# A change to a kernel

A Trainium2 kernel in Tile. Each change is traced through the code before it is run; then its result is given, and at the end why.

## The inputs

From the reference program:

~~~python
kernel_name = 'mk_adj_resnorm_d2_adj_512_871908'
def setup_inputs(seed: int = 0):
    np.random.seed(seed)
    _w = jnp.asarray
    def _rec_inputs():
        import jax
        import jax.numpy as jnp
        _gk = jax.random.key(seed)
        x = -0.001547 + 1.001 * jax.random.normal(jax.random.fold_in(_gk, 1), (128, 128, 512), jnp.float32)
        _a = jax.random.bernoulli(jax.random.fold_in(_gk, 2), 0.0625, (128, 128))
        _a = jnp.logical_or(_a, jnp.swapaxes(_a, -1, -2))
        _a = jnp.logical_or(_a, jnp.eye(128, dtype=bool))
        _af = _a.astype(jnp.float32)
        _af = _af * jax.random.uniform(jax.random.fold_in(_gk, 3), (128, 128), jnp.float32, 0.05, 0.237401)
        adj = _af
        return x, adj
    x, adj = _rec_inputs()
    def _L0_gnn_setup():
        import jax, jax.numpy as jnp
        import numpy as np
        key = jax.random.key(seed)
        k1, k2, k3, k4 = jax.random.split(key, 4)
        B, D, N = (4, 128, 512)
        scale = 1.0 / np.sqrt(2 * D)
        x = jax.random.normal(k1, (B, D, N), dtype=jnp.float32)
        W1 = jax.random.normal(k2, (D, D), dtype=jnp.float32) * scale
        W2 = jax.random.normal(k3, (D, D), dtype=jnp.float32) * scale
        b = jax.random.normal(k4, (D,), dtype=jnp.float32) * scale
        return {'x': x, 'W1': W1, 'W2': W2, 'b': b}
    _L0_gnn_all = _L0_gnn_setup()
    _L0_gnn_in = {k: v for k, v in _L0_gnn_all.items() if k in ('b', )}
    del _L0_gnn_all
    def _L1_gnn_setup():
        import jax, jax.numpy as jnp
        import numpy as np
        B, N, D, H = (16, 1025, 512, 8)
        LN_EPS = 1e-05
        def _make_mask(key, n):
            n_proto = n - 1
            adj = jax.random.bernoulli(key, 0.03, (n_proto, n_proto)).astype(jnp.float32)
            adj = jnp.clip(adj + adj.T + jnp.eye(n_proto, dtype=jnp.float32), 0.0, 1.0)
            mask = jnp.zeros((n, n), dtype=jnp.float32)
            mask = mask.at[0, :].set(1.0).at[:, 0].set(1.0)
            mask = mask.at[1:, 1:].set(adj)
            return mask
        key = jax.random.key(seed)
        ks = jax.random.split(key, 7)
        s = 1.0 / np.sqrt(D)
        return {'x': jax.random.normal(ks[0], (B, N, D), dtype=jnp.float32), 'w_qkv': jax.random.uniform(ks[1], (D, 3 * D), dtype=jnp.float32, minval=-s, maxval=s), 'w_proj': jax.random.uniform(ks[2], (D, D), dtype=jnp.float32, minval=-s, maxval=s), 'b_proj': jnp.zeros((D,), dtype=jnp.float32), 'ln_gamma': jnp.ones((D,), dtype=jnp.float32), 'ln_beta': jnp.zeros((D,), dtype=jnp.float32), 'attn_mask': _make_mask(ks[3], N)}
    _L1_gnn_all = _L1_gnn_setup()
    _L1_gnn_in = {k: v for k, v in _L1_gnn_all.items() if k in ('w_qkv', 'w_proj', 'b_proj', 'ln_gamma', 'ln_beta', )}
    del _L1_gnn_all
    return {
        "x": x,
        "adj": adj,
        "L0_gnn_b": _L0_gnn_in["b"],
        "L1_gnn_w_qkv": _L1_gnn_in["w_qkv"],
        "L1_gnn_w_proj": _L1_gnn_in["w_proj"],
        "L1_gnn_b_proj": _L1_gnn_in["b_proj"],
        "L1_gnn_ln_gamma": _L1_gnn_in["ln_gamma"],
        "L1_gnn_ln_beta": _L1_gnn_in["ln_beta"],
    }
~~~

## The kernel

This version passes the check below.

~~~python
from contextlib import ExitStack
import concourse.bass as bass
import concourse.tile as tile
from concourse import mybir
from concourse.masks import make_identity
from concourse._compat import with_exitstack
FP = mybir.dt.float32
FR = mybir.dt.float32r
I32 = mybir.dt.int32
AF = mybir.ActivationFunctionType
ALU = mybir.AluOpType
AX = mybir.AxisListType
H = 8
EPS = 1e-5
MASKED = -1e30
HIGH = -4096
HALF = 4096.0
@with_exitstack
def tile_adj_resnorm_d2(
    ctx: ExitStack,
    tc: tile.TileContext,
    x: bass.AP,
    adj: bass.AP,
    b0: bass.AP,
    w_qkv: bass.AP,
    w_proj: bass.AP,
    b_proj: bass.AP,
    ln_gamma: bass.AP,
    ln_beta: bass.AP,
    out: bass.AP,
):
    nc = tc.nc
    B, T, D = x.shape
    P = 128
    assert T == P and D == 512 and B % 4 == 0
    G = 4
    NG = B // G
    KC = D // P
    HD = D // H
    HP = H // 2
    scale = HD ** -0.5
    const = ctx.enter_context(tc.tile_pool(name="const", bufs=1))
    xpool = ctx.enter_context(tc.tile_pool(name="xpool", bufs=7))
    group = ctx.enter_context(tc.tile_pool(name="group", bufs=1))
    work = ctx.enter_context(tc.tile_pool(name="work", bufs=2))
    small = ctx.enter_context(tc.tile_pool(name="small", bufs=4))
    dram = ctx.enter_context(tc.tile_pool(name="dram", bufs=16, space=bass.MemoryType.DRAM))
    ps_1 = ctx.enter_context(tc.tile_pool(name="ps_1", bufs=4, space=bass.MemoryType.PSUM))
    ps_2 = ctx.enter_context(tc.tile_pool(name="ps_2", bufs=2, space=bass.MemoryType.PSUM))
    xs, x1s, rms, pa, mv0s, pts, hs, forms = {}, {}, {}, {}, {}, {}, {}, {}
    pps, qkTs, vs, pscs, es, ppts, eTs = {}, {}, {}, {}, {}, {}, {}
    pavs, oTs, xbs, pos, os, mv1s, norms = {}, {}, {}, {}, {}, {}, {}
    def load_x(b):
        xt = xpool.tile([P, D], FP, tag="xt", name=f"xt_{b}")
        nc.sync.dma_start(xt, x[b])
        xs[b] = xt
    adj_sb = const.tile([P, P], FP, name="adj_sb")
    nc.scalar.dma_start(adj_sb, adj)
    b0_sb = const.tile([P, 1], FP, name="b0_sb")
    nc.scalar.dma_start(b0_sb, b0.rearrange("(p o) -> p o", o=1))
    ident = const.tile([P, P], FP, name="ident")
    make_identity(nc, ident)
    adjT_ps = ps_1.tile([P, P], FP, tag="ps1", name="adjT_ps")
    nc.tensor.transpose(adjT_ps, adj_sb, ident)
    adjT = const.tile([P, P], FP, name="adjT")
    nc.vector.tensor_copy(adjT, adjT_ps)
    mask = const.tile([P, P], FP, name="mask")
    nc.vector.tensor_scalar(mask, adj_sb, 0.0, MASKED, op0=ALU.is_equal, op1=ALU.mult)
    mask_b = mask[:, None, :].to_broadcast([P, H, P])
    w_h = const.tile([P, KC, 3 * D], FR, name="w_h")
    w_l = const.tile([P, KC, 3 * D], FR, name="w_l")
    w_d = const.tile([P, KC, 3 * D], FR, name="w_d")
    raws = {}
    def part(c):
        if c < KC:
            return w_qkv[c * P : (c + 1) * P, 2 * D :], lambda w: w[:, c, 2 * D :]
        n, k = divmod(c - KC, 2)
        cs = slice(k * D + n * P, k * D + (n + 1) * P)
        return w_qkv[:, cs].rearrange("(c p) f -> p c f", p=P), lambda w: w[:, :, cs]
    def load_w(c):
        raws[c] = work.tile([P, D], FP, tag="o", bufs=5, name=f"wraw_{c}")
        src, _ = part(c)
        nc.sync.dma_start(raws[c] if c < KC else raws[c].rearrange("p (c f) -> p c f", c=KC), src)
    def split_w(c):
        dst = part(c)[1]
        shape = (lambda t: t) if c < KC else lambda t: t.rearrange("p (c f) -> p c f", c=KC)
        raw = raws.pop(c)
        wh = work.tile([P, D], FP, tag="xh", name=f"wh_{c}")
        nc.vector.tensor_scalar(wh.bitcast(I32), raw.bitcast(I32), HIGH, None, op0=ALU.bitwise_and)
        nc.scalar.copy(dst(w_h), shape(wh))
        nc.vector.tensor_tensor(raw, raw, wh, op=ALU.subtract)
        nc.scalar.activation(dst(w_l), shape(raw), AF.Copy, scale=HALF)
        nc.vector.scalar_tensor_tensor(
            dst(w_d), shape(wh), -1.0 / HALF, shape(raw), op0=ALU.mult, op1=ALU.add,
        )
    wproj_sb = const.tile([P, KC, D], FP, name="wproj_sb")
    def row(vec):
        return bass.AP(tensor=vec.tensor, offset=vec.offset, ap=[[0, P], [1, D]])
    bproj_sb = const.tile([P, D], FP, name="bproj_sb")
    gamma_sb = const.tile([P, D], FP, name="gamma_sb")
    mhalf = const.tile([P, G], FP, name="mhalf")
    nc.vector.memset(mhalf, -0.5)
    nc.scalar.activation(mhalf, mhalf, AF.Copy)
    def load_rest():
        nc.sync.dma_start(wproj_sb, w_proj.rearrange("(c p) f -> p c f", p=P))
        nc.sync.dma_start(bproj_sb, row(b_proj))
        nc.sync.dma_start(gamma_sb, row(ln_gamma))
    def norm_of(mv, n, name):
        ve = small.tile([P, n], FP, tag=f"ve{n}", name=f"ve_{name}")
        nc.gpsimd.tensor_scalar(ve, mv[:, :, 1], EPS, None, op0=ALU.add)
        r = small.tile([P, n], FP, tag=f"rstd{n}", name=f"rstd_{name}")
        nc.gpsimd.tensor_tensor(r, ve, mhalf[:, :n], op=ALU.pow)
        return r
    def shift_of(mv, r, n, name):
        nm = small.tile([P, n], FP, tag=f"nm{n}", name=f"nm_{name}")
        nc.gpsimd.tensor_scalar(nm, mv[:, :, 0], -1.0, None, op0=ALU.mult)
        nc.gpsimd.tensor_tensor(nm, nm, r, op=ALU.mult)
        return nm
    def stats(mv, src, name):
        st = small.tile([P, 6], FP, tag="bnst", name=f"st_{name}")
        nc.vector.bn_stats(st, src)
        nc.vector.bn_aggr(mv, st)
    def conv(b):
        g, i = divmod(b, G)
        if i == 0:
            rms[g] = small.tile([P, G], FP, tag="rm", name=f"rm_{g}")
        pa[b] = ps_1.tile([P, D], FP, tag="ps1", name=f"pa_{b}")
        nc.tensor.matmul(pa[b], adjT, xs[b], start=True, stop=True)
    def conv_max(b):
        g, i = divmod(b, G)
        nc.vector.tensor_reduce(rms[g][:, i : i + 1], pa.pop(b), AX.X, ALU.max)
    def relu_0(b, n):
        g, i = divmod(b, G)
        r = rms[g][:, i : i + n]
        nc.gpsimd.tensor_scalar(r, r, b0_sb, 0.0, op0=ALU.add, op1=ALU.max)
        if i == 0:
            mv0s[g] = small.tile([P, G, 2], FP, tag="mv0", name=f"mv0_{g}")
    def add_0(b):
        g, i = divmod(b, G)
        nc.scalar.activation(xs[b], xs[b], AF.Identity, bias=rms[g][:, i : i + 1])
    def stats_0(b):
        g, i = divmod(b, G)
        stats(mv0s[g][:, i, :], xs[b], f"0_{b}")
    def rstd_0(b, n):
        g, i = divmod(b, G)
        mv = mv0s[g][:, i : i + n, :]
        rstd = norm_of(mv, n, f"0_{b}")
        nm = shift_of(mv, rstd, n, f"0_{b}")
        for k in range(n):
            norms[b + k, 0] = rstd[:, k : k + 1], nm[:, k : k + 1]
    def norm_0(b):
        rstd, nm = norms.pop((b, 0))
        nc.scalar.activation(xs[b], xs[b], AF.Identity, bias=nm, scale=rstd)
    def keep_0(b):
        x1s[b] = dram.tile([P, D], FP, tag="x1", name=f"x1_{b}")
        nc.sync.dma_start(x1s[b], xs[b])
    def transpose_x(b):
        g, i = divmod(b, G)
        pts[b] = ps_1.tile([P, KC, P], FP, tag="ps1", name=f"ptx_{b}")
        xt = xs[b]
        for c in range(KC):
            nc.tensor.transpose(pts[b][:, c, :], xt[:, c * P : (c + 1) * P], ident)
    def split_x(b):
        g, i = divmod(b, G)
        if i == 0:
            forms[g] = [
                group.tile([P, KC, G, P], FR, tag=f"x{n}", name=f"x{n}_{g}") for n in "hld"
            ]
        fh, fl, fd = (f[:, :, i, :] for f in forms[g])
        pt = pts.pop(b)
        xh = work.tile([P, KC, P], FP, tag="xh", name=f"xh_{b}")
        nc.vector.tensor_scalar(xh.bitcast(I32), pt.bitcast(I32), HIGH, None, op0=ALU.bitwise_and)
        hs[b] = fh, xh
        nc.vector.tensor_tensor(fl, pt, xh, op=ALU.subtract)
        nc.vector.scalar_tensor_tensor(
            fd, fl.bitcast(FP), -HALF, xh, op0=ALU.mult, op1=ALU.add,
        )
    def split_high(b):
        nc.scalar.copy(*hs.pop(b))
    def product(key, two, terms):
        if two:
            pp = ps_2.tile([P, 2, D], FP, tag="ps2", name=f"pp_{key}")
            pm, pd = pp[:, 0, :], pp[:, 1, :]
        else:
            pm = ps_1.tile([P, D], FP, tag="ps1", name=f"pm_{key}")
            pd = ps_1.tile([P, D], FP, tag="ps1", name=f"pd_{key}")
        for kc in range(KC):
            h, l, _ = terms(kc)
            nc.tensor.matmul(pm, *h, start=(kc == 0), stop=False)
            nc.tensor.matmul(pm, *l, start=False, stop=(kc == KC - 1))
        for kc in range(KC):
            nc.tensor.matmul(pd, *terms(kc)[2], start=(kc == 0), stop=(kc == KC - 1))
        pps[key] = pm, pd
    def dense(g, j):
        parts = [*zip(forms[g], (w_h, w_l, w_d))]
        if j < G:
            product((g, j), j % 2 == 0, lambda kc: [(f[:, kc, j, :], w[:, kc, 2 * D :]) for f, w in parts])
            return
        c, k = divmod(j - G, 2)
        cs = slice(k * D + c * P, k * D + (c + 1) * P)
        product(
            (g, j), j % 2 == 0,
            lambda kc: [(w[:, kc, cs], f[:, kc].rearrange("p g t -> p (g t)")) for f, w in parts],
        )
    def dense_to(g, j):
        if g not in vs:
            vs[g] = group.tile([P, G, D], FP, tag="v", bufs=2, name=f"v_{g}")
            qkTs[g] = group.tile([P, 2 * KC, G, P], FP, tag="qkT", name=f"qkT_{g}")
        if j < G:
            return vs[g][:, j, :]
        c, k = divmod(j - G, 2)
        return qkTs[g][:, k * KC + c].rearrange("p g t -> p (g t)")
    def dense_main(g, j):
        nc.scalar.activation(dense_to(g, j), pps[g, j][0], AF.Copy, scale=1.0 + 1.0 / HALF)
    def dense_rest(g, j):
        dst = dense_to(g, j)
        nc.vector.tensor_tensor(dst, dst, pps.pop((g, j))[1], op=ALU.add)
    def scores(b):
        g, i = divmod(b, G)
        qkT = qkTs[g]
        pscs[b] = psc = ps_2.tile([P, 2, HP, P], FP, tag="ps2", name=f"psc_{b}")
        for hp in range(HP):
            for s in range(2):
                hs = slice(s * HD, (s + 1) * HD)
                nc.tensor.matmul(
                    psc[:, s, hp, :], qkT[hs, hp, i, :], qkT[hs, KC + hp, i, :],
                    start=True, stop=True,
                )
    def masked(b):
        e = work.tile([P, H, P], FP, tag="e", bufs=4, name=f"e_{b}")
        nc.vector.scalar_tensor_tensor(
            e, pscs.pop(b).rearrange("p s a m -> p (s a) m"), scale, mask_b,
            op0=ALU.mult, op1=ALU.add,
        )
        es[b] = e
    def row_max(b):
        nmax = small.tile([P, H], FP, tag="nmax", name=f"nmax_{b}")
        nc.vector.tensor_reduce(nmax, es[b], AX.X, ALU.max, negate=True)
        es[b] = es[b], nmax
    def exps(b):
        e, nmax = es[b]
        sums = small.tile([P, H], FP, tag="sums", name=f"sums_{b}")
        for j in range(H):
            nc.scalar.activation(
                e[:, j, :], e[:, j, :], AF.Exp, bias=nmax[:, j : j + 1],
                accum_out=sums[:, j : j + 1],
            )
        es[b] = e, sums
    def weights(b):
        e, sums = es[b]
        nc.vector.reciprocal(sums, sums)
        nc.vector.tensor_tensor(e, e, sums[:, :, None].to_broadcast([P, H, P]), op=ALU.mult)
    def transpose_e(b):
        e, _ = es.pop(b)
        ppts[b] = ps_2.tile([P, H, P], FP, tag="ps2", name=f"ppt_{b}")
        for j in range(H):
            nc.tensor.transpose(ppts[b][:, j, :], e[:, j, :], ident)
    def weights_T(b):
        eTs[b] = work.tile([P, H, P], FP, tag="eT", bufs=1, name=f"eT_{b}")
        nc.scalar.copy(eTs[b], ppts.pop(b))
    def attend(b):
        g, i = divmod(b, G)
        eT = eTs.pop(b)
        pavs[b] = ps_1.tile([P, HP, P], FP, tag="ps1", name=f"pav_{b}")
        for hp in range(HP):
            for s in range(2):
                h = 2 * hp + s
                nc.tensor.matmul(
                    pavs[b][s * HD : (s + 1) * HD, hp, :], vs[g][:, i, h * HD : (h + 1) * HD],
                    eT[:, s * HP + hp, :], start=True, stop=True,
                )
    def heads(b):
        oTs[b] = work.tile([P, HP, P], FP, tag="oT", name=f"oT_{b}")
        nc.scalar.copy(oTs[b], pavs.pop(b))
    def residual(b):
        xbs[b] = work.tile([P, D], FP, tag="xb", bufs=4, name=f"xb_{b}")
        nc.sync.dma_start(xbs[b], x1s.pop(b))
    def residual_beta(b):
        nc.gpsimd.dma_start(xbs[b], row(ln_beta), accum_op=ALU.add)
    def project(b):
        oT = oTs.pop(b)
        pos[b] = ps_1.tile([P, D], FP, tag="ps1", name=f"po_{b}")
        for c in range(KC):
            nc.tensor.matmul(
                pos[b], oT[:, c, :], wproj_sb[:, c, :], start=(c == 0), stop=(c == KC - 1),
            )
    def projected(b):
        os[b] = work.tile([P, D], FP, tag="o", bufs=5, name=f"o_{b}")
        nc.vector.tensor_tensor(os[b], pos.pop(b), bproj_sb, op=ALU.add)
        if b < B - G:
            nc.gpsimd.dma_start(xbs[b], os[b], accum_op=ALU.add)
    def stats_1(b):
        mv1s[b] = small.tile([P, 1, 2], FP, tag="mv1", name=f"mv1_{b}")
        stats(mv1s[b][:, 0, :], os[b], f"1_{b}")
        norms[b, 1] = norm_of(mv1s[b], 1, f"1_{b}")
    def norm_1(b):
        o = os[b]
        if b >= B - G:
            nc.vector.tensor_tensor(xbs[b], xbs[b], o, op=ALU.add)
        nc.vector.scalar_tensor_tensor(
            o, o, mv1s.pop(b)[:, 0, 0:1], gamma_sb, op0=ALU.subtract, op1=ALU.mult,
        )
        nc.vector.scalar_tensor_tensor(
            o, o, norms.pop((b, 1)), xbs.pop(b), op0=ALU.mult, op1=ALU.add,
        )
    def stats_2(b):
        mv = small.tile([P, 1, 2], FP, tag="mv2", name=f"mv2_{b}")
        stats(mv[:, 0, :], os[b], f"2_{b}")
        rstd = norm_of(mv, 1, f"2_{b}")
        norms[b, 2] = rstd, shift_of(mv, rstd, 1, f"2_{b}")
    def norm_2(b):
        o = os.pop(b)
        rstd, nm = norms.pop((b, 2))
        nc.scalar.activation(o, o, AF.Identity, bias=nm, scale=rstd)
        nc.sync.dma_start(out[b], o)
    plan = []
    def at(place, f, *a):
        plan.append((place, len(plan), f, a))
    CHUNK, DENSE, STEP = 2.8, 33.9, 7.85
    PERIOD = DENSE + G * STEP
    def normed(b, u, v, w, z):
        at(u, stats_1, b)
        at(v, norm_1, b)
        at(w, stats_2, b)
        at(z, norm_2, b)
    def attention(g, t, step):
        for i in range(G):
            u = t + step * i
            now, last, nxt, far = (
                (lambda place, f, *a, k=k: at(u + place, f, (g + k) * G + i, *a))
                if 0 <= g + k < NG else (lambda *a: None)
                for k in (0, -1, 1, 2)
            )
            back = 4.45 - step if i else 0.0
            last(back, transpose_e)
            last(back + 1.1, weights_T)
            now(1.4 if i else 2.3, scores)
            now(2.6 if i else 3.4, masked)
            now(3.5, row_max)
            now(6.3, exps)
            if g >= 0:
                nxt(2.5 if i else 1.0, transpose_x)
                nxt(3.0 if i else 1.5, split_x)
                nxt(4.6, split_high)
            if g >= 0:
                far(-20.0, load_x)
                far((1.3, 2.9, 2.9, 4.9)[i], conv)
                far((2.2, 3.8, 3.8, 5.8)[i], conv_max)
            last(3.5, attend)
            last(4.4, heads)
            last(5.4, project)
            last(8.8, projected)
            last(-12.0, residual)
            last(-8.0, residual_beta)
            if NG - 1 <= g:
                v = u + 8.9 if g == NG else u + 12.5 + 2.0 * i
                normed((g - 1) * G + i, v, v + 1.5, v + 3.1, v + (8.6 if g == NG else 5.6))
                now(10.0, weights)
    def dense_steps(g, js, t):
        for n, j in enumerate(js):
            u = t + CHUNK * n
            at(u, dense, g, j)
            at(u + 1.9, dense_main, g, j)
            at(u + CHUNK, dense_rest, g, j)
    def beside_dense(g, t):
        if g + 1 < NG:
            b = (g + 1) * G
            u = t if g else t + 19.5
            at(u - 1.0, relu_0, b, G)
            for i in range(G):
                at(u + 0.6 + 1.3 * i, add_0, b + i)
                at(u + 1.3 + 1.3 * i, stats_0, b + i)
            at(u + 6.5, rstd_0, b, G)
            for i in range(G):
                at(u + 9.0 + 1.0 * i, norm_0, b + i)
                at(u + 10.0 + 1.0 * i, keep_0, b + i)
        for i in range(G):
            if g > 0:
                at(t + 6.0 + 3.0 * i, weights, (g - 1) * G + i)
            if g > 1:
                u = t + (10.0 + 5.0 * i if g < NG - 1 else (4.0, 9.0, 14.0, 27.6)[i])
                normed((g - 2) * G + i, u, u + 2.0, u + 3.5, u + 6.0)
    for b in range(G):
        at(-20, load_x, b)
        u = -15 + 1.75 * b
        at(u, conv, b)
        at(u + 1.8, conv_max, b)
        at(u + 2.5, relu_0, b, 1)
        at(u + 2.9, add_0, b)
        at(u + 3.6, stats_0, b)
        at(u + 4.5, rstd_0, b, 1)
        at(u + 6.0, norm_0, b)
        at(u + 7.0, keep_0, b)
        at(u + 7.0, transpose_x, b)
        at(u + 8.2 + 0.7 * b, split_x, b)
        at(u + 8.9 + 0.7 * b, split_high, b)
        if b < 3:
            at(-16, load_x, G + b)
        else:
            at(2, load_x, G + b)
        at(11.1, conv, G + b)
        at(12 + b, conv_max, G + b)
    places = [-10.5, -8.9, -7.2, -4.9] + [5 + 3.0 * n for n in range(2 * KC)]
    for c, place in enumerate(places):
        at(places[c - 5] + 0.1 if c >= 5 else -19, load_w, c)
        at(place, split_w, c)
    at(places[-1], load_rest)
    for g in range(NG):
        t = PERIOD * g
        beside_dense(g, t)
        if g < NG - 1:
            dense_steps(g, range(3 * KC), t)
            attention(g, t + DENSE, STEP)
        else:
            dense_steps(g, range(G, 3 * KC), t)
            t += 2 * KC * CHUNK + 0.4
            attention(g, t, 6.6)
            t += G * 6.6
            dense_steps(g, range(G), t)
            attention(NG, t + G * CHUNK + 0.4, 5.6)
    def run(steps, engines):
        with tc.manual_schedule(engines=engines):
            for _, _, f, a in steps:
                f(*a)
    plan.sort(key=lambda p: p[:2])
    run([p for p in plan if p[0] < 0], None)
    run([p for p in plan if p[0] >= 0], {mybir.EngineType.PE, mybir.EngineType.Activation})
_INS = [
    "x", "adj", "L0_gnn_b", "L1_gnn_w_qkv", "L1_gnn_w_proj", "L1_gnn_b_proj",
    "L1_gnn_ln_gamma", "L1_gnn_ln_beta",
]
def kernel(**inputs):
    import numpy as _np
    import concourse.bacc as _bacc
    import concourse.tile as _tile
    from concourse.bass_utils import run_bass_kernel_spmd as _run
    nc = _bacc.Bacc("TRN2", target_bir_lowering=False, num_devices=1)
    arrays, args = {}, []
    for name in _INS:
        a = _np.ascontiguousarray(inputs[name])
        arrays[f"in_{name}_dram"] = a
        args.append(nc.dram_tensor(f"in_{name}_dram", a.shape, mybir.dt.from_np(a.dtype), kind="ExternalInput").ap())
    args.append(nc.dram_tensor("out_dram", inputs["x"].shape, FP, kind="ExternalOutput").ap())
    with _tile.TileContext(nc) as tc:
        tile_adj_resnorm_d2(tc, *args)
    r = _run(nc, [arrays], core_ids=[0])
    return r.results[0]["out_dram"]
~~~

## The check

Each version is built for the chip and then run in the instruction-level simulator with its race detector on. The run must end, and the outputs must be finite and agree with the reference within bounds. A version can fail by a data race, a semaphore race, a deadlock, NaN or inf, wrong values, a read of memory that it has not written, or a refusal by the build. The simulator fills memory that was never written with NaN and refuses most reads of bytes that still belong to an earlier tile. Tile gives a tile its slot at its first write; tiles of one tag take their slots in the order in which the code first writes them, while other ready work may be reordered; a deadlock over slots is found when the kernel is built.

## Change 1, to the kernel above

~~~diff
--- before.py
+++ after.py
@@ -40,21 +40,21 @@
     HP = H // 2
     scale = HD ** -0.5
     const = ctx.enter_context(tc.tile_pool(name="const", bufs=1))
-    xpool = ctx.enter_context(tc.tile_pool(name="xpool", bufs=7))
+    xpool = ctx.enter_context(tc.tile_pool(name="xpool", bufs=6))
     group = ctx.enter_context(tc.tile_pool(name="group", bufs=1))
     work = ctx.enter_context(tc.tile_pool(name="work", bufs=2))
     small = ctx.enter_context(tc.tile_pool(name="small", bufs=4))
     dram = ctx.enter_context(tc.tile_pool(name="dram", bufs=16, space=bass.MemoryType.DRAM))
     ps_1 = ctx.enter_context(tc.tile_pool(name="ps_1", bufs=4, space=bass.MemoryType.PSUM))
     ps_2 = ctx.enter_context(tc.tile_pool(name="ps_2", bufs=2, space=bass.MemoryType.PSUM))
-    xs, x1s, rms, pa, mv0s, pts, hs, forms = {}, {}, {}, {}, {}, {}, {}, {}
+    xs, x1s, rms, pa, mv0s, pts, hs = {}, {}, {}, {}, {}, {}, {}
     pps, qkTs, vs, pscs, es, ppts, eTs = {}, {}, {}, {}, {}, {}, {}
-    pavs, oTs, xbs, pos, os, mv1s, norms = {}, {}, {}, {}, {}, {}, {}
+    pavs, oTs, xbs, os, mv1s, norms = {}, {}, {}, {}, {}, {}
     def load_x(b):
         xt = xpool.tile([P, D], FP, tag="xt", name=f"xt_{b}")
         nc.sync.dma_start(xt, x[b])
         xs[b] = xt
-    adj_sb = const.tile([P, P], FP, name="adj_sb")
+    adj_sb = work.tile([P, D], FP, tag="xh", name="adj_sb")[:, :P]
     nc.scalar.dma_start(adj_sb, adj)
     b0_sb = const.tile([P, 1], FP, name="b0_sb")
     nc.scalar.dma_start(b0_sb, b0.rearrange("(p o) -> p o", o=1))
@@ -70,40 +70,47 @@
     w_h = const.tile([P, KC, 3 * D], FR, name="w_h")
     w_l = const.tile([P, KC, 3 * D], FR, name="w_l")
     w_d = const.tile([P, KC, 3 * D], FR, name="w_d")
+    p_h = const.tile([P, KC, D], FR, name="p_h")
+    p_l = const.tile([P, KC, D], FR, name="p_l")
+    p_d = const.tile([P, KC, D], FR, name="p_d")
+    qkv_forms, proj_forms = (w_h, w_l, w_d), (p_h, p_l, p_d)
     raws = {}
     def part(c):
         if c < KC:
-            return w_qkv[c * P : (c + 1) * P, 2 * D :], lambda w: w[:, c, 2 * D :]
+            return w_qkv[c * P : (c + 1) * P, 2 * D :], [w[:, c, 2 * D :] for w in qkv_forms]
+        if c >= 3 * KC:
+            c -= 3 * KC
+            return w_proj[c * P : (c + 1) * P, :], [w[:, c, :] for w in proj_forms]
         n, k = divmod(c - KC, 2)
         cs = slice(k * D + n * P, k * D + (n + 1) * P)
-        return w_qkv[:, cs].rearrange("(c p) f -> p c f", p=P), lambda w: w[:, :, cs]
+        return w_qkv[:, cs].rearrange("(c p) f -> p c f", p=P), [w[:, :, cs] for w in qkv_forms]
+    def shaped(c, t):
+        return t.rearrange("p (c f) -> p c f", c=KC) if KC <= c < 3 * KC else t
     def load_w(c):
-        raws[c] = work.tile([P, D], FP, tag="o", bufs=5, name=f"wraw_{c}")
-        src, _ = part(c)
-        nc.sync.dma_start(raws[c] if c < KC else raws[c].rearrange("p (c f) -> p c f", c=KC), src)
+        if c < 3 * KC:
+            raws[c] = work.tile([P, H * P], FP, tag="e", bufs=4, name=f"wraw_{c}")[:, :D]
+        else:
+            raws[c] = work.tile([P, D], FP, tag="o", bufs=4, name=f"wraw_{c}")
+        nc.sync.dma_start(shaped(c, raws[c]), part(c)[0])
     def split_w(c):
-        dst = part(c)[1]
-        shape = (lambda t: t) if c < KC else lambda t: t.rearrange("p (c f) -> p c f", c=KC)
+        _, (dst_h, dst_l, dst_d) = part(c)
         raw = raws.pop(c)
         wh = work.tile([P, D], FP, tag="xh", name=f"wh_{c}")
         nc.vector.tensor_scalar(wh.bitcast(I32), raw.bitcast(I32), HIGH, None, op0=ALU.bitwise_and)
-        nc.scalar.copy(dst(w_h), shape(wh))
+        nc.scalar.copy(dst_h, shaped(c, wh))
         nc.vector.tensor_tensor(raw, raw, wh, op=ALU.subtract)
-        nc.scalar.activation(dst(w_l), shape(raw), AF.Copy, scale=HALF)
+        nc.scalar.activation(dst_l, shaped(c, raw), AF.Copy, scale=HALF)
         nc.vector.scalar_tensor_tensor(
-            dst(w_d), shape(wh), -1.0 / HALF, shape(raw), op0=ALU.mult, op1=ALU.add,
-        )
-    wproj_sb = const.tile([P, KC, D], FP, name="wproj_sb")
+            dst_d, shaped(c, wh), -1.0 / HALF, shaped(c, raw), op0=ALU.mult, op1=ALU.add,
+        )
     def row(vec):
         return bass.AP(tensor=vec.tensor, offset=vec.offset, ap=[[0, P], [1, D]])
-    bproj_sb = const.tile([P, D], FP, name="bproj_sb")
     gamma_sb = const.tile([P, D], FP, name="gamma_sb")
     mhalf = const.tile([P, G], FP, name="mhalf")
     nc.vector.memset(mhalf, -0.5)
+    square = const.tile([P, D], mybir.dt.bfloat16, name="square")
     nc.scalar.activation(mhalf, mhalf, AF.Copy)
-    def load_rest():
-        nc.sync.dma_start(wproj_sb, w_proj.rearrange("(c p) f -> p c f", p=P))
-        nc.sync.dma_start(bproj_sb, row(b_proj))
+    def load_gamma():
         nc.sync.dma_start(gamma_sb, row(ln_gamma))
     def norm_of(mv, n, name):
         ve = small.tile([P, n], FP, tag=f"ve{n}", name=f"ve_{name}")
@@ -123,7 +130,7 @@
     def conv(b):
         g, i = divmod(b, G)
         if i == 0:
-            rms[g] = small.tile([P, G], FP, tag="rm", name=f"rm_{g}")
+            rms[g] = small.tile([P, G], FP, tag="rm", bufs=2, name=f"rm_{g}")
         pa[b] = ps_1.tile([P, D], FP, tag="ps1", name=f"pa_{b}")
         nc.tensor.matmul(pa[b], adjT, xs[b], start=True, stop=True)
     def conv_max(b):
@@ -133,21 +140,31 @@
         g, i = divmod(b, G)
         r = rms[g][:, i : i + n]
         nc.gpsimd.tensor_scalar(r, r, b0_sb, 0.0, op0=ALU.add, op1=ALU.max)
+    def add_0(b):
+        g, i = divmod(b, G)
         if i == 0:
-            mv0s[g] = small.tile([P, G, 2], FP, tag="mv0", name=f"mv0_{g}")
-    def add_0(b):
-        g, i = divmod(b, G)
-        nc.scalar.activation(xs[b], xs[b], AF.Identity, bias=rms[g][:, i : i + 1])
+            mv0s[g] = [small.tile([P, G], FP, tag=f"{n}0", bufs=2, name=f"{n}0_{g}") for n in ("sum", "ssq")]
+        nc.scalar.activation(
+            xs[b], xs[b], AF.Identity, bias=rms[g][:, i : i + 1], accum_out=mv0s[g][0][:, i : i + 1],
+        )
+    def mean_0(b, n):
+        g, i = divmod(b, G)
+        m = mv0s[g][0][:, i : i + n]
+        nc.gpsimd.tensor_scalar(m, m, -1.0 / D, None, op0=ALU.mult)
     def stats_0(b):
         g, i = divmod(b, G)
-        stats(mv0s[g][:, i, :], xs[b], f"0_{b}")
+        nc.scalar.activation(
+            square, xs[b], AF.Square, bias=mv0s[g][0][:, i : i + 1],
+            accum_out=mv0s[g][1][:, i : i + 1],
+        )
     def rstd_0(b, n):
         g, i = divmod(b, G)
-        mv = mv0s[g][:, i : i + n, :]
-        rstd = norm_of(mv, n, f"0_{b}")
-        nm = shift_of(mv, rstd, n, f"0_{b}")
+        nmean, ssq = (m[:, i : i + n] for m in mv0s[g])
+        nc.gpsimd.tensor_scalar(ssq, ssq, 1.0 / D, EPS, op0=ALU.mult, op1=ALU.add)
+        nc.gpsimd.tensor_tensor(ssq, ssq, mhalf[:, :n], op=ALU.pow)
+        nc.gpsimd.tensor_tensor(nmean, nmean, ssq, op=ALU.mult)
         for k in range(n):
-            norms[b + k, 0] = rstd[:, k : k + 1], nm[:, k : k + 1]
+            norms[b + k, 0] = ssq[:, k : k + 1], nmean[:, k : k + 1]
     def norm_0(b):
         rstd, nm = norms.pop((b, 0))
         nc.scalar.activation(xs[b], xs[b], AF.Identity, bias=nm, scale=rstd)
@@ -160,23 +177,20 @@
         xt = xs[b]
         for c in range(KC):
             nc.tensor.transpose(pts[b][:, c, :], xt[:, c * P : (c + 1) * P], ident)
-    def split_x(b):
-        g, i = divmod(b, G)
-        if i == 0:
-            forms[g] = [
-                group.tile([P, KC, G, P], FR, tag=f"x{n}", name=f"x{n}_{g}") for n in "hld"
-            ]
-        fh, fl, fd = (f[:, :, i, :] for f in forms[g])
-        pt = pts.pop(b)
-        xh = work.tile([P, KC, P], FP, tag="xh", name=f"xh_{b}")
-        nc.vector.tensor_scalar(xh.bitcast(I32), pt.bitcast(I32), HIGH, None, op0=ALU.bitwise_and)
-        hs[b] = fh, xh
-        nc.vector.tensor_tensor(fl, pt, xh, op=ALU.subtract)
+    x_forms = [group.tile([P, KC, G, P], FR, name=f"x_{n}") for n in "hld"]
+    def split(key, src, dsts):
+        fh, fl, fd = dsts
+        xh = work.tile([P, KC, P], FP, tag="xh", name=f"xh_{key}")
+        nc.vector.tensor_scalar(xh.bitcast(I32), src.bitcast(I32), HIGH, None, op0=ALU.bitwise_and)
+        hs[key] = fh, xh
+        nc.vector.tensor_tensor(fl, src, xh, op=ALU.subtract)
         nc.vector.scalar_tensor_tensor(
             fd, fl.bitcast(FP), -HALF, xh, op0=ALU.mult, op1=ALU.add,
         )
-    def split_high(b):
-        nc.scalar.copy(*hs.pop(b))
+    def split_x(b):
+        split(b, pts.pop(b), [f[:, :, b % G, :] for f in x_forms])
+    def split_high(key):
+        nc.scalar.copy(*hs.pop(key))
     def product(key, two, terms):
         if two:
             pp = ps_2.tile([P, 2, D], FP, tag="ps2", name=f"pp_{key}")
@@ -192,9 +206,9 @@
             nc.tensor.matmul(pd, *terms(kc)[2], start=(kc == 0), stop=(kc == KC - 1))
         pps[key] = pm, pd
     def dense(g, j):
-        parts = [*zip(forms[g], (w_h, w_l, w_d))]
+        parts = [*zip(x_forms, qkv_forms)]
         if j < G:
-            product((g, j), j % 2 == 0, lambda kc: [(f[:, kc, j, :], w[:, kc, 2 * D :]) for f, w in parts])
+            product((g, j), False, lambda kc: [(f[:, kc, j, :], w[:, kc, 2 * D :]) for f, w in parts])
             return
         c, k = divmod(j - G, 2)
         cs = slice(k * D + c * P, k * D + (c + 1) * P)
@@ -203,11 +217,12 @@
             lambda kc: [(w[:, kc, cs], f[:, kc].rearrange("p g t -> p (g t)")) for f, w in parts],
         )
     def dense_to(g, j):
-        if g not in vs:
-            vs[g] = group.tile([P, G, D], FP, tag="v", bufs=2, name=f"v_{g}")
+        if j < G:
+            if (g, j) not in vs:
+                vs[g, j] = group.tile([P, D], FP, tag="v", bufs=5, name=f"v_{g}_{j}")
+            return vs[g, j]
+        if g not in qkTs:
             qkTs[g] = group.tile([P, 2 * KC, G, P], FP, tag="qkT", name=f"qkT_{g}")
-        if j < G:
-            return vs[g][:, j, :]
         c, k = divmod(j - G, 2)
         return qkTs[g][:, k * KC + c].rearrange("p g t -> p (g t)")
     def dense_main(g, j):
@@ -260,33 +275,43 @@
         nc.scalar.copy(eTs[b], ppts.pop(b))
     def attend(b):
         g, i = divmod(b, G)
-        eT = eTs.pop(b)
+        eT, v = eTs.pop(b), vs.pop((g, i))
         pavs[b] = ps_1.tile([P, HP, P], FP, tag="ps1", name=f"pav_{b}")
         for hp in range(HP):
             for s in range(2):
                 h = 2 * hp + s
                 nc.tensor.matmul(
-                    pavs[b][s * HD : (s + 1) * HD, hp, :], vs[g][:, i, h * HD : (h + 1) * HD],
+                    pavs[b][s * HD : (s + 1) * HD, hp, :], v[:, h * HD : (h + 1) * HD],
                     eT[:, s * HP + hp, :], start=True, stop=True,
                 )
     def heads(b):
-        oTs[b] = work.tile([P, HP, P], FP, tag="oT", name=f"oT_{b}")
-        nc.scalar.copy(oTs[b], pavs.pop(b))
+        oTs[b] = [work.tile([P, HP, P], FR, tag=f"o{n}", bufs=1, name=f"o{n}_{b}") for n in "hld"]
+        split(("o", b), pavs.pop(b), oTs[b])
     def residual(b):
-        xbs[b] = work.tile([P, D], FP, tag="xb", bufs=4, name=f"xb_{b}")
+        xbs[b] = work.tile([P, D], FP, tag="xb", bufs=3, name=f"xb_{b}")
         nc.sync.dma_start(xbs[b], x1s.pop(b))
     def residual_beta(b):
         nc.gpsimd.dma_start(xbs[b], row(ln_beta), accum_op=ALU.add)
     def project(b):
-        oT = oTs.pop(b)
-        pos[b] = ps_1.tile([P, D], FP, tag="ps1", name=f"po_{b}")
-        for c in range(KC):
-            nc.tensor.matmul(
-                pos[b], oT[:, c, :], wproj_sb[:, c, :], start=(c == 0), stop=(c == KC - 1),
+        parts = [*zip(oTs.pop(b), proj_forms)]
+        product(("o", b), b % G != 0, lambda kc: [(f[:, kc, :], w[:, kc, :]) for f, w in parts])
+    def projected_main(b):
+        os[b] = work.tile([P, D], FP, tag="o", bufs=4, name=f"o_{b}")
+        if b < B - G:
+            nc.scalar.activation(os[b], pps["o", b][0], AF.Copy, scale=1.0 + 1.0 / HALF)
+        else:
+            nc.vector.scalar_tensor_tensor(
+                os[b], pps["o", b][0], 1.0 + 1.0 / HALF, xs["bias"], op0=ALU.mult, op1=ALU.add,
             )
-    def projected(b):
-        os[b] = work.tile([P, D], FP, tag="o", bufs=5, name=f"o_{b}")
-        nc.vector.tensor_tensor(os[b], pos.pop(b), bproj_sb, op=ALU.add)
+    def projected_rest(b):
+        nc.vector.tensor_tensor(os[b], os[b], pps.pop(("o", b))[1], op=ALU.add)
+    def bias(b):
+        if b < B - G:
+            nc.gpsimd.dma_start(os[b], row(b_proj), accum_op=ALU.add)
+    def load_bias():
+        xs["bias"] = xpool.tile([P, D], FP, tag="xt", name="bias")
+        nc.sync.dma_start(xs["bias"], row(b_proj))
+    def residual_o(b):
         if b < B - G:
             nc.gpsimd.dma_start(xbs[b], os[b], accum_op=ALU.add)
     def stats_1(b):
@@ -316,61 +341,75 @@
     plan = []
     def at(place, f, *a):
         plan.append((place, len(plan), f, a))
-    CHUNK, DENSE, STEP = 2.8, 33.9, 7.85
-    PERIOD = DENSE + G * STEP
+    CHUNK = 2.8
+    STARTS = [0.0, 7.3, 17.4, 27.5, 34.8]
+    DENSE = (2 * KC + 2) * CHUNK
+    PERIOD = DENSE + STARTS[-1]
     def normed(b, u, v, w, z):
+        at(u - 14.0, residual, b)
+        at(u - 10.0, residual_beta, b)
+        at(u - 4.0, residual_o, b)
         at(u, stats_1, b)
         at(v, norm_1, b)
         at(w, stats_2, b)
         at(z, norm_2, b)
-    def attention(g, t, step):
+    def projection(b, u):
+        at(u, project, b)
+        at(u + 1.9, projected_main, b)
+        at(u + 2.8, projected_rest, b)
+        at(u + 3.0, bias, b)
+    def attention(g, t, starts):
         for i in range(G):
-            u = t + step * i
+            u = t + starts[i]
             now, last, nxt, far = (
                 (lambda place, f, *a, k=k: at(u + place, f, (g + k) * G + i, *a))
                 if 0 <= g + k < NG else (lambda *a: None)
                 for k in (0, -1, 1, 2)
             )
-            back = 4.45 - step if i else 0.0
-            last(back, transpose_e)
-            last(back + 1.1, weights_T)
-            now(1.4 if i else 2.3, scores)
-            now(2.6 if i else 3.4, masked)
+            last(0.0, transpose_e)
+            last(1.0, weights_T)
+            now(0.95, scores)
+            now(2.1, masked)
             now(3.5, row_max)
             now(6.3, exps)
-            if g >= 0:
-                nxt(2.5 if i else 1.0, transpose_x)
-                nxt(3.0 if i else 1.5, split_x)
-                nxt(4.6, split_high)
-            if g >= 0:
-                far(-20.0, load_x)
-                far((1.3, 2.9, 2.9, 4.9)[i], conv)
-                far((2.2, 3.8, 3.8, 5.8)[i], conv_max)
-            last(3.5, attend)
-            last(4.4, heads)
-            last(5.4, project)
-            last(8.8, projected)
-            last(-12.0, residual)
-            last(-8.0, residual_beta)
+            nxt(2.0, transpose_x)
+            nxt(2.5, split_x)
+            nxt(3.3, split_high)
+            u += 2.5
+            if i and 0 < g:
+                projection((g - 1) * G + i - 1, u)
+                u += 2.8
+            last(0.0, attend)
+            last(1.0, heads)
+            last(1.7, lambda b: split_high(("o", b)))
+            u += 1.0
+            if 0 < g != NG - 1 and i < G - 1:
+                dense_step(min(g, NG - 1), i + 1, u)
+                u += 2.8
+            far(-20.0, load_x)
+            far(0.0, conv)
+            far(1.0, conv_max)
             if NG - 1 <= g:
                 v = u + 8.9 if g == NG else u + 12.5 + 2.0 * i
                 normed((g - 1) * G + i, v, v + 1.5, v + 3.1, v + (8.6 if g == NG else 5.6))
                 now(10.0, weights)
+    def dense_step(g, j, u):
+        at(u, dense, g, j)
+        at(u + 1.9, dense_main, g, j)
+        at(u + CHUNK, dense_rest, g, j)
     def dense_steps(g, js, t):
         for n, j in enumerate(js):
-            u = t + CHUNK * n
-            at(u, dense, g, j)
-            at(u + 1.9, dense_main, g, j)
-            at(u + CHUNK, dense_rest, g, j)
+            dense_step(g, j, t + CHUNK * n)
     def beside_dense(g, t):
         if g + 1 < NG:
             b = (g + 1) * G
             u = t if g else t + 19.5
             at(u - 1.0, relu_0, b, G)
             for i in range(G):
-                at(u + 0.6 + 1.3 * i, add_0, b + i)
-                at(u + 1.3 + 1.3 * i, stats_0, b + i)
-            at(u + 6.5, rstd_0, b, G)
+                at(u + 0.6 + 0.9 * i, add_0, b + i)
+                at(u + 5.0 + 0.9 * i, stats_0, b + i)
+            at(u + 4.5, mean_0, b, G)
+            at(u + 8.0, rstd_0, b, G)
             for i in range(G):
                 at(u + 9.0 + 1.0 * i, norm_0, b + i)
                 at(u + 10.0 + 1.0 * i, keep_0, b + i)
@@ -387,6 +426,7 @@
         at(u + 1.8, conv_max, b)
         at(u + 2.5, relu_0, b, 1)
         at(u + 2.9, add_0, b)
+        at(u + 3.3, mean_0, b, 1)
         at(u + 3.6, stats_0, b)
         at(u + 4.5, rstd_0, b, 1)
         at(u + 6.0, norm_0, b)
@@ -394,30 +434,48 @@
         at(u + 7.0, transpose_x, b)
         at(u + 8.2 + 0.7 * b, split_x, b)
         at(u + 8.9 + 0.7 * b, split_high, b)
-        if b < 3:
+        if b < 2:
             at(-16, load_x, G + b)
         else:
             at(2, load_x, G + b)
         at(11.1, conv, G + b)
         at(12 + b, conv_max, G + b)
-    places = [-10.5, -8.9, -7.2, -4.9] + [5 + 3.0 * n for n in range(2 * KC)]
+    places = [-10.5, -8.9, -7.2, -4.9] + [5 + 3.0 * n for n in range(2 * KC)] + [56, 62, 68, 74]
     for c, place in enumerate(places):
         at(places[c - 5] + 0.1 if c >= 5 else -19, load_w, c)
         at(place, split_w, c)
-    at(places[-1], load_rest)
+    at(places[3 * KC - 1], load_gamma)
+    at(PERIOD * (NG - 1), load_bias)
+    t = 0.0
     for g in range(NG):
-        t = PERIOD * g
         beside_dense(g, t)
+        if g == 0:
+            dense_steps(g, range(3 * KC), t)
+            t += 3 * KC * CHUNK
+            attention(g, t, (0.0, 4.5, 9.0, 13.5))
+            t += 18.0
+            continue
+        chunks = [*range(G, 3 * KC)]
+        dense_steps(g, chunks[:1], t)
+        t += CHUNK
+        if g > 1:
+            projection((g - 1) * G - 1, t)
+            t += CHUNK
+        dense_steps(g, chunks[1:], t)
+        t += len(chunks[1:]) * CHUNK
         if g < NG - 1:
-            dense_steps(g, range(3 * KC), t)
-            attention(g, t + DENSE, STEP)
+            dense_step(g, 0, t)
+            t += CHUNK
+            attention(g, t, STARTS)
+            t += STARTS[-1]
         else:
-            dense_steps(g, range(G, 3 * KC), t)
-            t += 2 * KC * CHUNK + 0.4
-            attention(g, t, 6.6)
-            t += G * 6.6
-            dense_steps(g, range(G), t)
-            attention(NG, t + G * CHUNK + 0.4, 5.6)
+            attention(g, t, (0.0, 3.6, 10.0, 16.4))
+            t += 22.8
+            dense_step(g, 0, t)
+            projection(g * G - 1, t + CHUNK)
+            t += 2 * CHUNK
+            attention(NG, t, (0.0, 6.0, 15.0, 24.0))
+            projection(B - 1, t + 32.0)
     def run(steps, engines):
         with tc.manual_schedule(engines=engines):
             for _, _, f, a in steps:
~~~

### Trace

1. Hunks, in order.
- `xpool` 7→6 slots; `adj_sb` moves to tag `xh`.
- New `p_h/p_l/p_d` [128,4,512]; `wraw_0..11` on tag `e` (4), `wraw_12..15` on tag `o` (5→4).
- `wproj_sb`, `bproj_sb` removed; `square` bf16 added; `load_gamma`.
- `rm` bufs 2; layer-0 statistics via `accum_out` into `sum0`, `ssq0`; `mean_0`.
- `x_forms` allocated once; `split` shared.
- v products on `ps1`; `v` per row, 5 slots.
- `heads` splits into `oh/ol/od` (1 slot each); `xb` 3; `project` uses `product`; `bias`, `load_bias`, `residual_o`.
- New places in `normed`, `projection`, `attention`, `beside_dense`, prologue and main loop.

2. SBUF bytes per partition, small tiles taken at 32 B. const: 73728 + 24576 + 1536 (ident, adjT, mask) + 2048 + 1024 + 64 = 102976. xpool 12288. group: 24576 + 10240 + 16384 = 51200. work: xh 4096, e 16384, o 8192, eT 4096, oh/ol/od 6144, xb 6144 = 45056. small: 8 tags × 128 + 6 × 32 = 1216. Total 212736. The Trainium skill, "SBUF — State Buffer", gives about 208 KiB usable = 212992. It fits by 256 bytes; the limit is approximate, and the body of `make_identity` is not printed.

3. Timeline. g=0: dense at 0..30.8, attention at T=33.6, then t=51.6. g=1: chunk 4 at 51.6, `dense_step(1,0)` at 74.0, T=76.8, then t=111.6. From g=2 a period is 28.0 + 34.8 = 62.8, equal to `PERIOD`. The lambdas read `u` when called, so `far` and the `last` calls after `u += 2.5` use the advanced `u`.

4. Is every column of `rm_g` written before `relu_0` reads it? Writer: `tensor_reduce(rms[g][:, i : i + 1], pa.pop(b), ...)`, placed by `far(1.0, conv_max)`. Reader: `r = rms[g][:, i : i + n]` with n=4, placed by `at(u - 1.0, relu_0, b, G)`, `u = t if g`.
- attention(0): u = 33.6 + start + 2.5 + 1.0. `conv_max` of b=8..11 lands at 38.1, 42.6, 47.1, 51.6.
- `beside_dense(1, 51.6)` puts `relu_0(8, 4)` at 50.6, before 51.6.
- Middle trip, i=3: 27.5 + 2.5 + 2.8 + 1.0 = 33.8 for `conv`, T+34.8 for `conv_max`; the next t is T+34.8, so `relu_0` is at T+33.8. The gap is again 1.0.
- Last trip: attention(29) with `beside_dense(30)` for `rm_31`, same figures.
- Before the change column 3 was written at T+23.55+5.8 = T+29.35 and read at T+30.4.
`plan.sort` therefore traces `relu_0(8,4)` ahead of `conv_max(11)`. Tile's dependencies follow trace order, so the later reduce is ordered after the GpSimd access, not before it. `rm_2` has its slot from 38.1; column 3 has no writer under that name. With two slots held by `rm_0` and `rm_1`, those bytes belong to an earlier tile. The read is of foreign data on every schedule. `rm_1` is clean: written 12..15, read at 18.5.

5. `x_forms` reuse. `split_x` overwrites column i at T+2.5, 9.8, 19.9, 30.0. `dense(g,j)` reads column j at T−2.8, 3.5, 13.6, 23.7. Each read comes first. Chunks 4..11 precede T. For g=31 nothing overwrites them.

6. Dictionary order. `attend` pops `vs[g,i]` after `dense_rest`: in attention(32), rest at −2.8, 6.3, 15.1, 24.1 against attend at 2.5, 11.3, 20.3, 29.3. `project` follows `split_high(("o", b))`: in attention(31) 4.2/6.1, 10.6/12.5, 17.0/18.9, 23.4/25.6; for b=127, 31.0/32.0. `residual_o` follows `bias`: b=3 has bias at t+5.8 and `residual_o` at t+21; b=120 has 9.1 and 12.0. `p_*` are split by 74, and the first `project` is at 86.6. `load_bias` at 1946.8 precedes the first read by b=124, near 1996.8. No missing key.

7. Slots.
- `e`: five loads at −19 on four slots. `wraw_4` needs `split_w(0)` at −10.5, which depends only on earlier loads. `wraw_8` (−4.8) needs `split_w(4)` at 5; `keep_0(2)` and `keep_0(3)` may sit behind it, but no PE or ACT step before 5 needs them. The last raw is split at 26, `masked(0)` is at 35.7.
- `xt`: `xt_10` (26.1) needs `xt_4`, freed by `keep_0` at 29.5 and the transpose at 35.6. Sync is outside the fixed engines in the second `run`, and `conv(10)` is at 46.1 on PE, after the transpose.
- `v`: four old plus `v_g_0`; `v_g_1` is written at T+5.4, after attend at T+2.5.
- `oh/ol/od`: `project(b-1)` at start+2.5 precedes `heads(b)` at start+6.3.
- `o`: four live, freed at t+16..31, next written at t+39.7.
- `xb`: the fourth (t+11) waits for `norm_1` at t+12 on DVE, which needs only the first row's DMAs and statistics.
- `xh`: `split_high` at 3.3 and 4.2 frees each before the third tile. `adj_sb` is done after the mask and the transpose.
No cycle appears.

8. PSUM. `dense(g,11)` and `dense(g,0)` hold four `ps1` banks; both are released by T+0, before `ptx` at T+2.0. `dense(g,1)` at 3.5 takes the two free banks beside `ptx` and `pav`. On `ps2`, chunk 4 and the projection at t+2.8 fill both slots, and chunk 6 comes at t+8.4, after both rests. `pm` and `pd` lie in separate banks and each group opens with `start=(kc == 0)`. The `scalar_tensor_tensor` of `projected_main` has one PSUM input; the new GpSimd operands are all SBUF.

9. Statistics. `add_0` ends at u+3.3, `mean_0` is at 4.5, `stats_0` runs 5.0..7.7, `rstd_0` is at 8.0, `norm_0` from 9.0. `sum0` becomes −mean, `Square` with that bias gives the centred sum, then `1/D`, EPS and the power −0.5. The Trainium skill, "ScalarE activation tables: per-element evaluation and per-set limits", says the accumulator adds fp32 results, so the bf16 `square` is a discard. The residual is still x1 + beta + o with the bias inside o.

10. Weighing. A refusal for space is possible, given a margin of 256 bytes against an approximate limit, but the sum does not show it. The riskiest slot waits of step 7 close. The fault of step 4 is certain: `relu_0(8, 4)` reads column 3 of `rm_2` before `conv_max(11)` writes it. A column that skips bias and relu would come only afterwards. The forecast is that the build succeeds and the simulator refuses that read as another tile's data.

Verdict before the run: it reads memory that it has not written, or goes out of bounds (chance of passing: 3 in 100).

### Result

The version read memory that it had not written, or went out of bounds.

~~~text
RuntimeError: Attempt to read data for sbuf tensor rm_2_592 (id: 81) accessed memory that's potentially conflicting with
  - rm_0_131 (line 133, id: 34)
~~~

## Trying a fix

Step 4 found this: `rm_2` in the message is its tile, and `rm_0` is the earlier tile whose bytes column 3 still holds. The repair must trace `relu_0` after the last `conv_max` yet before `add_0`; moving `relu_0` serves every group with one line.

~~~diff
--- before.py
+++ after.py
@@ -405,5 +405,5 @@
             b = (g + 1) * G
             u = t if g else t + 19.5
-            at(u - 1.0, relu_0, b, G)
+            at(u + 0.3, relu_0, b, G)
             for i in range(G):
                 at(u + 0.6 + 0.9 * i, add_0, b + i)
~~~

`relu_0(8, 4)` moves to 51.9, after `conv_max(11)` at 51.6 and before `add_0(8)` at 52.2; the margin of 0.3 exceeds any rounding, and the middle trips keep it. PE and ACT order stays as it was, and space is unchanged. The new wait of `add_0` on the last reduce rests on `conv(11)` at 50.6, so no cycle shows. A fault later than the stopped read remains possible. Chance of passing: 86 in 100.

The patched version passed the check.

The run confirms the new place of `relu_0`; it was not run on a chip. The patch cures the fault: the read now follows the last writer. It gives up lead, 0.3 instead of 1.6 before the first `add_0`. Moving `far(0.0, conv)` and `far(1.0, conv_max)` earlier together is another place, which was not run. "serves every group" is too wide: group 0 has its own line, `at(u + 2.5, relu_0, b, 1)`, which was sound.

## Why change 1 failed

The deciding rule comes from the code: `plan.sort` fixes the trace order, and a reader traced before its writer waits for nothing there. Before the change, `far` used fixed offsets from the row's start, which kept the last reduce ahead of the same `u - 1.0`. In the code (not run on a chip) the later reduce overwrites column 3, and `add_0(11)` adds a maximum without `b0_sb` or relu.

The trace in hindsight. Step 4 decided it, and its forecast of a refused read held. The small-pool count of step 2 holds: eight four-slot tags (`ve1`, `rstd1`, `nm1`, `bnst`, `nmax`, `sums`, `mv1`, `mv2`) give 1024, and `rm`, `sum0`, `ssq0` with two slots each give 192, together 1216. Step 2 rested on a padding of 32 B per partition, an approximate limit and the unprinted `make_identity`. The runs settle the open doubts: the build found space and no slot deadlock, and the patched version passed, so the check met no second fault behind the first.

To carry over. When a change moves the places of a sorted step plan, recompute the place of the last per-column writer of each shared tile against the place of any step that reads those columns, including steps whose own line did not change.
